# A change to a kernel

A Trainium2 kernel in Tile. Each change is traced through the code before it is run; then its result is given, and at the end why.

## The reference

~~~python
import numpy as np
import jax
import jax.numpy as jnp
def _softmax(x, axis=-1):
    return jax.nn.softmax(x, axis=axis)
def _gelu(x):
    return jax.nn.gelu(x, approximate=True)
def _silu(x):
    return jax.nn.silu(x)
def _sigmoid(x):
    return jax.nn.sigmoid(x)
def _layernorm(x, axis=-1, eps=1e-05):
    m = jnp.mean(x, axis=axis, keepdims=True)
    v = jnp.var(x, axis=axis, keepdims=True)
    return (x - m) / jnp.sqrt(v + eps)
def _scatter_add(tgt, idx, src, axis=0):
    return tgt.at[idx].add(src)
def _segment_sum(src, seg, n):
    return jax.ops.segment_sum(src, seg, n)
kernel_name = 'mk_macaron_d1_jaxref_r4_5a853a'
def setup_inputs(seed: int=0):
    np.random.seed(seed)
    _w = jnp.asarray
    def _L0_attn_setup():
        import jax, jax.numpy as jnp
        import numpy as np
        B, S, D, H = (2, 512, 256, 16)
        HD = D // H
        key = jax.random.key(seed)
        ks = jax.random.split(key, 5)
        return {'x': jax.random.normal(ks[0], (B, S, D), dtype=jnp.float32), 'qkv_w': jax.random.normal(ks[1], (3 * D, D), dtype=jnp.float32) * (1.0 / np.sqrt(D)), 'qkv_b': jax.random.normal(ks[2], (3 * D,), dtype=jnp.float32) * 0.02, 'proj_w': jax.random.normal(ks[3], (D, D), dtype=jnp.float32) * (1.0 / np.sqrt(D)), 'proj_b': jax.random.normal(ks[4], (D,), dtype=jnp.float32) * 0.02}
    _L0_attn_in = _L0_attn_setup()
    def _L0_ffn_setup():
        import jax, jax.numpy as jnp
        import numpy as np
        TOP_K = 4
        CAP_FACTOR = 4
        def swiglu(x, w1, w2, w3):
            return jax.nn.silu(x @ w1) * (x @ w3) @ w2
        key = jax.random.key(seed)
        ks = jax.random.split(key, 8)
        B, S, D, H, E = (2, 512, 256, 128, 32)
        Hs = 2 * H
        sd = lambda *sh: 1.0 / np.sqrt(sh[-2])
        x = jax.random.normal(ks[0], (B, S, D), dtype=jnp.float32)
        Wg = jax.random.normal(ks[1], (D, E), dtype=jnp.float32) * (1.0 / np.sqrt(D))
        W1 = jax.random.normal(ks[2], (E, D, H), dtype=jnp.float32) * (1.0 / np.sqrt(D))
        W3 = jax.random.normal(ks[3], (E, D, H), dtype=jnp.float32) * (1.0 / np.sqrt(D))
        W2 = jax.random.normal(ks[4], (E, H, D), dtype=jnp.float32) * (1.0 / np.sqrt(H))
        Ws1 = jax.random.normal(ks[5], (D, Hs), dtype=jnp.float32) * (1.0 / np.sqrt(D))
        Ws3 = jax.random.normal(ks[6], (D, Hs), dtype=jnp.float32) * (1.0 / np.sqrt(D))
        Ws2 = jax.random.normal(ks[7], (Hs, D), dtype=jnp.float32) * (1.0 / np.sqrt(Hs))
        return {'x': x, 'Wg': Wg, 'W1': W1, 'W2': W2, 'W3': W3, 'Ws1': Ws1, 'Ws2': Ws2, 'Ws3': Ws3}
    _L0_ffn_in = _L0_ffn_setup()
    _d = {'L0_attn_x': _L0_attn_in['x'], 'L0_attn_qkv_w': _L0_attn_in['qkv_w'], 'L0_attn_qkv_b': _L0_attn_in['qkv_b'], 'L0_attn_proj_w': _L0_attn_in['proj_w'], 'L0_attn_proj_b': _L0_attn_in['proj_b'], 'L0_ffn_Wg': _L0_ffn_in['Wg'], 'L0_ffn_W1': _L0_ffn_in['W1'], 'L0_ffn_W2': _L0_ffn_in['W2'], 'L0_ffn_W3': _L0_ffn_in['W3'], 'L0_ffn_Ws1': _L0_ffn_in['Ws1'], 'L0_ffn_Ws2': _L0_ffn_in['Ws2'], 'L0_ffn_Ws3': _L0_ffn_in['Ws3']}
    _x0 = _d['L0_attn_x']
    _d['L0_attn_x'] = jax.random.normal(jax.random.fold_in(jax.random.key(seed), 1), (1, 4096, 256), dtype=_x0.dtype)
    del _x0
    return _d
def reference(L0_attn_x, L0_attn_qkv_w, L0_attn_qkv_b, L0_attn_proj_w, L0_attn_proj_b, L0_ffn_Wg, L0_ffn_W1, L0_ffn_W2, L0_ffn_W3, L0_ffn_Ws1, L0_ffn_Ws2, L0_ffn_Ws3):
    def _L0_attn_ref(x, qkv_w, qkv_b, proj_w, proj_b):
        import jax, jax.numpy as jnp
        import numpy as np
        B, S, D, H = (2, 512, 256, 16)
        HD = D // H
        b, s, d = x.shape
        qkv = jnp.einsum('bsd,ed->bse', x, qkv_w) + qkv_b
        qkv = qkv.reshape(b, s, 3, H, HD)
        q = jnp.transpose(qkv[:, :, 0], (0, 2, 1, 3))
        k = jnp.transpose(qkv[:, :, 1], (0, 2, 1, 3))
        v = jnp.transpose(qkv[:, :, 2], (0, 2, 1, 3))
        scale = 1.0 / jnp.sqrt(jnp.asarray(HD, dtype=x.dtype))
        scores = jnp.einsum('bhqe,bhke->bhqk', q, k) * scale
        attn = jax.nn.softmax(scores, axis=-1)
        out = jnp.einsum('bhqk,bhke->bhqe', attn, v)
        out = jnp.transpose(out, (0, 2, 1, 3)).reshape(b, s, d)
        out = jnp.einsum('bsd,ed->bse', out, proj_w) + proj_b
        return out
    def _L0_ffn_ref(x, Wg, W1, W2, W3, Ws1, Ws2, Ws3):
        import jax, jax.numpy as jnp
        import numpy as np
        TOP_K = 4
        CAP_FACTOR = 4
        def swiglu(x, w1, w2, w3):
            return jax.nn.silu(x @ w1) * (x @ w3) @ w2
        B, S, D = x.shape
        E = Wg.shape[1]
        T = B * S
        xf = x.reshape(T, D)
        scores = jax.nn.softmax(xf @ Wg, axis=-1)
        weights, indices = jax.lax.top_k(scores, TOP_K)
        P = T * TOP_K
        pair_expert = indices.reshape(-1)
        pair_token = jnp.repeat(jnp.arange(T), TOP_K)
        pair_weight = weights.reshape(-1).astype(xf.dtype)
        C = CAP_FACTOR * P // E
        y = jnp.zeros_like(xf)
        for e in range(E):
            pos = jnp.nonzero(pair_expert == e, size=C, fill_value=P)[0]
            valid = pos < P
            safe = jnp.minimum(pos, P - 1)
            tok = jnp.where(valid, pair_token[safe], 0)
            w = jnp.where(valid, pair_weight[safe], 0.0)
            xg = xf[tok]
            out = swiglu(xg, W1[e], W2[e], W3[e]) * w[:, None]
            y = y.at[tok].add(out)
        z = swiglu(xf, Ws1, Ws2, Ws3)
        return (y + z).reshape(B, S, D)
    x = L0_attn_x
    x = x + 0.5 * _L0_ffn_ref(_layernorm(x, axis=-1), L0_ffn_Wg, L0_ffn_W1, L0_ffn_W2, L0_ffn_W3, L0_ffn_Ws1, L0_ffn_Ws2, L0_ffn_Ws3)
    x = x + _L0_attn_ref(_layernorm(x, axis=-1), L0_attn_qkv_w, L0_attn_qkv_b, L0_attn_proj_w, L0_attn_proj_b)
    x = x + 0.5 * _L0_ffn_ref(_layernorm(x, axis=-1), L0_ffn_Wg, L0_ffn_W1, L0_ffn_W2, L0_ffn_W3, L0_ffn_Ws1, L0_ffn_Ws2, L0_ffn_Ws3)
    return x
_drawn_inputs = setup_inputs
def setup_inputs(seed=0):
    import zlib
    import numpy as np
    out = dict(_drawn_inputs(seed))
    spreads = {}
    factors = {'L0_attn_proj_b': 3.162}
    for name, (base, spread) in spreads.items():
        noise = np.random.default_rng([zlib.crc32(name.encode()), seed]).standard_normal(out[name].shape)
        drawn = base * np.exp(spread * noise) if base else spread * noise
        out[name] = jnp.asarray(drawn.astype(out[name].dtype))
    for name, factor in factors.items():
        out[name] = (out[name] * factor).astype(out[name].dtype)
    return out
~~~

## The kernel

This version passes the check below. Parts that the changes do not touch are left out, as marked.

~~~python
from contextlib import ExitStack
import concourse.bass as bass
import concourse.tile as tile
from concourse import mybir
from concourse._compat import with_exitstack
from concourse.bass_isa import ReduceOp
from concourse.masks import make_identity, make_upper_triangular
F32 = mybir.dt.float32
I32 = mybir.dt.int32
U32 = mybir.dt.uint32
AF = mybir.ActivationFunctionType
ALU = mybir.AluOpType
AX = mybir.AxisListType
PSUM = bass.MemoryType.PSUM
DRAM = bass.MemoryType.DRAM
P = 128
T = 4096
D = 256
NT = T // P
NC = D // P
EPS = 1e-5
NH = 16
HD = 16
HP = 32
NG = NH * HP // P
HG = NH // NG
HV = HD + 1
QB = 512
QT = QB // P
NQB = T // QB
SCALE = 0.25
SAFE = 60.0
E = 32
K = 4
H = 128
HS = 256
CAP = 4 * T * K // E
S0 = 512
LOW = 256
BO = 128
NOV = 24
NOVMAX = 112
NSLOT = E * S0 + NOVMAX * BO
CLEARED = E * S0 + NOV * BO
PIECES = 24
RW = D + 2 * K
KR = K + 1
BIG = float(1 << 20)
ORDERED = {getattr(mybir.EngineType, n) for n in ("PE", "Activation", "DVE", "SP")}
# ... lines 50 to 64 left out
):
    nc = tc.nc
    const = ctx.enter_context(tc.tile_pool(name="const", bufs=1))
    dram = ctx.enter_context(tc.tile_pool(name="dram", bufs=1, space=DRAM))
    x_in = x.rearrange("b (t p) d -> p (b t) d", p=P)
    x_out = out.rearrange("b (t p) d -> p (b t) d", p=P)
    xgs = [dram.tile([NSLOT + P, RW], F32, name=f"xg{i}") for i in range(2)]
    ys = dram.tile([NSLOT + T * KR, D], F32, name="ys")
    by_token = ys[NSLOT:, :].rearrange("(t p k) d -> p t k d", p=P, k=KR)
    x1 = dram.tile([T, D], F32, name="x1")
    x1_at = x1[:].rearrange("(t p) d -> p t d", p=P)
    qd = dram.tile([NQB, NG, P, QB], F32, name="qd")
    ident = const.tile([P, P], F32, name="ident")
    make_identity(nc, ident[:])
    before = const.tile([P, P], F32, name="before")
    make_upper_triangular(nc, before[:], val=1.0, diag=False)
    ones = const.tile([P, P], F32, name="ones")
    nc.gpsimd.memset(ones[:], 1.0)
    def iota(name, shape, pattern, base, step):
        t = const.tile(shape, F32, name=name)
        nc.gpsimd.iota(
            t[:], pattern, base=base, channel_multiplier=step, allow_small_or_imprecise_dtypes=True
        )
        return t
# ... lines 89 to 93 left out
    first = const.tile([P, E], F32, name="first")
    nc.vector.tensor_scalar(first[:], iota_e[:], float(S0), None, ALU.mult)
    zeros = const.tile([P, RW], F32, name="zeros")
    nc.vector.memset(zeros[:], 0.0)
    wg_sb = const.tile([P, NC, E], F32, name="wg_sb")
    nc.scalar.dma_start(wg_sb[:], wg.rearrange("(c p) e -> p c e", p=P))
    ws13_sb = const.tile([P, NC, 2 * HS], F32, name="ws13_sb")
    nc.scalar.dma_start(ws13_sb[:], ws13.rearrange("(c p) h -> p c h", p=P))
    ws2_sb = const.tile([P, HS // P, D], F32, name="ws2_sb")
    nc.scalar.dma_start(ws2_sb[:], ws2.rearrange("(c p) d -> p c d", p=P))
    wproj_sb = const.tile([P, NG // 2, D], F32, name="wproj_sb")
# ... lines 105 to 111 left out
    bqk_sb = const.tile([P, 2 * NG], F32, name="bqk_sb")
    nc.scalar.dma_start(bqk_sb[:], bqk)
    def normalize(pool, xt, xn, n, on_act=False):
        mv = pool.tile([P, n, 2], F32, tag="mv", name="mv")
        for i in range(n):
            st = pool.tile([P, 6], F32, tag="st", name="st")
            nc.vector.bn_stats(st[:], xt[:, i, :])
            nc.vector.bn_aggr(mv[:, i, :], st[:])
        ve = pool.tile([P, n], F32, tag="ve", name="ve")
        nc.vector.tensor_scalar(ve[:], mv[:, :, 1], EPS, None, ALU.add)
        r = pool.tile([P, n], F32, tag="r", name="r")
        r2 = pool.tile([P, n], F32, tag="r2", name="r2")
# ... lines 124 to 129 left out
        for _ in range(3):
# ... lines 131 to 145 left out
    def turned(pm, xn, n, xT, copy):
        for c in range(NC):
            for i0 in range(0, n, QT):
                tp = pm.tile([P, QB], F32, tag="m", name="tp")
                for i in range(QT):
                    nc.tensor.transpose(
                        tp[:, i * P : (i + 1) * P], xn[i0 + i][:, c * P : (c + 1) * P], ident[:]
                    )
                copy(xT[:, c, i0 * P : (i0 + QT) * P], tp[:])
                yield
    class Layer:
        def __init__(self, index, keep, n, copy):
            self.index, self.n, self.copy = index, n, copy
            self.xg = xgs[index]
            self.nch = NT // n
            self.wk = keep.tile([P, NT, K], F32, name=f"wk{index}")
            self.sidx = keep.tile([P, NT, K], I32, name=f"sidx{index}")
            for name, m in (("count", E), ("held", E), ("total", 1), ("shift", E)):
                t = keep.tile([P, m], F32, name=f"{name}{index}")
                nc.vector.memset(t[:], 0.0)
                setattr(self, name, t)
            self.given = keep.tile([P, 3, self.nch, E], F32, name=f"given{index}")
        def route(self, ch, xt, pool, pm):
# ... lines 169 to 172 left out
            def tile(shape, name, dtype=F32, bufs=1):
                return pool.tile(shape, dtype, tag=name, name=name, bufs=bufs)
            def over_e(a):
                return a.unsqueeze(2).to_broadcast(shape)
            def over_t(a):
                return a.unsqueeze(1).to_broadcast(shape)
            xr = tile([P, n, RW], "xr", bufs=3 if self.index == 0 else 2)
            xT = tile([P, NC, n * P], "xT", bufs=self.nch if self.index == 0 else 1)
# ... lines 181 to 185 left out
            lg = pm.tile([P, n, E], F32, tag="m", name="lg")
# ... lines 187 to 226 left out
            pos_ps = pm.tile([P, 2, n, E], F32, tag="m", name="pos_ps")
# ... lines 228 to 268 left out
            over = tile(shape, "over")
# ... lines 270 to 308 left out
        def shared(self, ch, xt, xT, pool, pm):
            nh = HS // P
            for i0 in range(0, self.n, QT):
                hT = pool.tile([P, nh, QB], F32, tag="shT", name="shT")
                for hc in range(nh):
                    u = pool.tile([P, QB], F32, tag="u", name="u")
                    for j in range(2):
                        ps = pm.tile([P, QB], F32, tag="m", name="sh_ps")
                        h0 = j * HS + hc * P
                        for c in range(NC):
                            nc.tensor.matmul(
                                ps[:],
                                ws13_sb[:, c, h0 : h0 + P],
                                xT[:, c, i0 * P : (i0 + QT) * P],
                                start=(c == 0),
                                stop=(c == NC - 1),
                            )
                        if j == 0:
                            th = pool.tile([P, QB], F32, tag="th", name="th")
                            nc.scalar.activation(th[:], ps[:], AF.Tanh, scale=0.5)
                            nc.vector.scalar_tensor_tensor(
                                u[:], th[:], 1.0, ps[:], ALU.add, ALU.mult
                            )
                        else:
                            nc.vector.tensor_mul(hT[:, hc, :], u[:], ps[:])
                        yield
                for i in range(0, QT, 2):
                    o = pm.tile([P, 2, D], F32, tag="m", name="so")
                    for j in range(2):
                        for hc in range(nh):
                            nc.tensor.matmul(
                                o[:, j, :],
                                hT[:, hc, (i + j) * P : (i + j + 1) * P],
                                ws2_sb[:, hc, :],
                                start=(hc == 0),
                                stop=(hc == nh - 1),
                            )
                    t = i0 + i
                    nc.vector.scalar_tensor_tensor(
                        xt[:, t : t + 2, :], o[:], 0.25, xt[:, t : t + 2, :], ALU.mult, ALU.add
                    )
                    yield
            t0 = ch * self.n
            nc.sync.dma_start(by_token[:, t0 : t0 + self.n, K, :], xt[:])
        def shared_half(self, xt, xT, t0, pool, pm):
            nh = HS // P
            made = []
            for hc in range(nh):
                pair = []
                for j in range(2):
                    ps = pm.tile([P, QB], F32, tag="m", name="sh_ps")
                    h0 = j * HS + hc * P
                    for c in range(NC):
                        nc.tensor.matmul(
                            ps[:],
                            ws13_sb[:, c, h0 : h0 + P],
                            xT[:, c, :],
                            start=(c == 0),
                            stop=(c == NC - 1),
                        )
                    pair.append(ps)
                th = pool.tile([P, QB], F32, tag="th", name="th", bufs=4)
                nc.scalar.activation(th[:], pair[0][:], AF.Tanh, scale=0.5)
                made.append((th, *pair))
            yield
            hT = pool.tile([P, nh, QB], F32, tag="shT", name="shT", bufs=3)
            for hc, (th, h1, h3) in enumerate(made):
                u = pool.tile([P, QB], F32, tag="u", name="u")
                nc.vector.scalar_tensor_tensor(u[:], th[:], 1.0, h1[:], ALU.add, ALU.mult)
                nc.vector.tensor_mul(hT[:, hc, :], u[:], h3[:])
            yield
            for i in range(0, QT, 2):
                o = pm.tile([P, 2, D], F32, tag="m", name="so")
                for j in range(2):
                    for hc in range(nh):
                        nc.tensor.matmul(
                            o[:, j, :],
                            hT[:, hc, (i + j) * P : (i + j + 1) * P],
                            ws2_sb[:, hc, :],
                            start=(hc == 0),
                            stop=(hc == nh - 1),
                        )
                part = xt[:, i : i + 2, :]
                nc.vector.scalar_tensor_tensor(part, o[:], 0.25, part, ALU.mult, ALU.add)
            nc.sync.dma_start(by_token[:, t0 : t0 + QT, K, :], xt)
            yield
        def low(self, pool):
            least = pool.tile([P, 1], F32, name="least", bufs=1)
            nc.vector.tensor_reduce(least[:], self.count[:], AX.X, ALU.min)
            flag = pool.tile([P, 1], I32, name="low", bufs=1)
            nc.vector.tensor_scalar(flag[:], least[:], float(LOW), None, ALU.is_lt)
            return flag
        def clear_low(self, pool):
            n = LOW // P
            shape = [P, E, n]
            at = pool.tile(shape, F32, name="at", bufs=1)
# ... lines 405 to 411 left out
            row = pool.tile(shape, F32, name="low_row", bufs=1)
# ... lines 413 to 423 left out
            away = pool.tile([P, 1], F32, name="low_away", bufs=1)
            nc.vector.tensor_scalar(away[:], iota_p[:], float(NSLOT), None, ALU.add)
            rowi = pool.tile([P, E * n], I32, name="low_rowi", bufs=1)
# ... lines 427 to 436 left out
        def experts(self, low=None):
            if low is not None:
                few = nc.values_load(low[0:1, 0:1], min_val=0, max_val=1)
                with tc.If(few > 0), tc.tile_pool(name="low", bufs=1) as pool:
                    self.clear_low(pool)
            with (
                tc.tile_pool(name=f"expert{self.index}", bufs=3, reuse_waits="tile") as pool,
                tc.tile_pool(name=f"ps_t{self.index}", bufs=2, space=PSUM) as ps_t,
                tc.tile_pool(name=f"ps_h{self.index}", bufs=4, space=PSUM) as ps_h,
                tc.tile_pool(name=f"ps_o{self.index}", bufs=2, space=PSUM) as ps_o,
# ... lines 447 to 460 left out
        def share_out(self, pool, pm, scratch):
            def tile(n, name, dtype=F32, pool=pool):
                name = f"{name}_{self.index}"
                return pool.tile([P, n], dtype, tag=name, name=name, bufs=1)
            self.wrow = tile(NOVMAX, "wrow", I32)
            self.eb = tile(NOVMAX, "eb")
            self.more = tile(1, "more", I32)
            nc.vector.tensor_scalar(self.more[:], self.total[:], float(NOV), None, ALU.is_gt)
            whole = tile(1, "whole", I32, scratch)
            nc.vector.tensor_copy(whole[:], iota_p[:])
            nc.vector.tensor_scalar(
                whole[:], whole[:], E.bit_length() - 1, None, ALU.arith_shift_right
            )
            mod = tile(1, "mod", F32, scratch)
            nc.vector.tensor_copy(mod[:], whole[:])
            nc.vector.tensor_scalar(mod[:], mod[:], -float(E), iota_p[:], ALU.mult, ALU.add)
            expert_of = tile(P, "expert_of", F32, scratch)
            nc.vector.tensor_scalar(expert_of[:], ones[:], mod[:], None, ALU.mult)
            halves = []
            nch = P // E
            for h in range(self.nch // nch):
                columns = tile(3, f"columns{h}")
                for i in range(3):
                    tp = pm.tile([P, P], F32, tag="m", name="given_ps")
                    part = self.given[:, i, h * nch : (h + 1) * nch, :]
                    nc.tensor.transpose(tp[:], part.rearrange("p c e -> p (c e)"), ident[:])
                    nc.vector.tensor_copy(columns[:, i : i + 1], tp[:, 0:1])
                end = tile(1, f"end{h}")
                nc.vector.tensor_add(end[:], columns[:, 0:1], columns[:, 1:2])
                member = tile(NOVMAX, f"member{h}")
                inside = tile(NOVMAX, "inside", F32, scratch)
                nc.vector.tensor_scalar(member[:], iota_b[:], columns[:, 0:1], None, ALU.is_ge)
                nc.vector.tensor_scalar(inside[:], iota_b[:], end[:], None, ALU.is_lt)
                nc.vector.tensor_mul(member[:], member[:], inside[:])
                halves.append((member, columns))
            ps = pm.tile([P, NOVMAX], F32, tag="m", name="eb_ps")
            for h, (member, _) in enumerate(halves):
                nc.tensor.matmul(
                    ps[:],
                    expert_of[:],
                    member[:],
                    start=(h == 0),
                    stop=(h == len(halves) - 1),
                )
            nc.vector.tensor_copy(self.eb[:], ps[:])
            nc.vector.tensor_scalar(
                self.wrow[:], self.eb[:], float(P), iota_p[:], ALU.mult, ALU.add
            )
            self.halves = halves
        def clear_rest(self, pool, ps_t, halves):
            nch = P // E
            taken = pool.tile([P, nch, E], F32, tag="taken", name="taken", bufs=1)
# ... lines 513 to 519 left out
            tp = ps_t.tile([P, P], F32, tag="tp", name="taken_ps")
            nc.tensor.transpose(tp[:], taken[:].rearrange("p c e -> p (c e)"), ident[:])
            ps = ps_t.tile([P, NOVMAX], F32, tag="tp", name="limit_ps")
            for h, (member, columns) in enumerate(halves):
                limit = pool.tile([P, 1], F32, tag="limit", name="limit", bufs=1)
# ... lines 525 to 532 left out
            full = pool.tile([P, NOVMAX], F32, tag="full", name="full", bufs=1)
            nc.vector.tensor_scalar(full[:], iota_b[:], float(BO), iota_p[:], ALU.mult, ALU.add)
            row = pool.tile([P, NOVMAX], F32, tag="row", name="row", bufs=1)
# ... lines 536 to 539 left out
            away = pool.tile([P, 1], F32, tag="away", name="away", bufs=1)
            nc.vector.tensor_scalar(away[:], iota_p[:], float(NSLOT), None, ALU.add)
            rowi = pool.tile([P, NOVMAX], I32, tag="rowi", name="rowi", bufs=1)
# ... lines 543 to 552 left out
            def weights(i):
                if i < len(blocks):
                    made.append(self.load_weights(*blocks[i], pool))
            def rows(i):
                if i < len(blocks):
                    made[i].update(self.load_rows(*blocks[i], pool))
# ... lines 559 to 572 left out
        def load_weights(self, kind, i, pool):
            tag = "w" if kind == "expert" else "wb"
            w = pool.tile([P, 2 * NC * H + D], F32, tag=tag, name=tag, bufs=4)
# ... lines 576 to 585 left out
        def load_rows(self, kind, i, pool):
# ... lines 587 to 591 left out
            xb = pool.tile([P, n, RW], F32, tag=tag, name=tag)
# ... lines 593 to 598 left out
        def turn(self, b, pool, ps_t):
            n, xb = b["n"], b["xb"]
            xT = pool.tile([P, NC, S0], F32, tag="xT", name="xT", bufs=2)
            for c in range(NC):
                tp = ps_t.tile([P, S0], F32, tag="tp", name="xbt_ps")
# ... lines 604 to 611 left out
            pair = pool.tile([P, S0 // P, K], F32, tag="pair", name="pair")
# ... lines 613 to 615 left out
            to = pool.tile([P, S0 // P], F32, tag="to", name="to")
            nc.vector.tensor_reduce(to[:, :n], pair[:, :n], AX.X, ALU.add)
            toi = pool.tile([P, S0 // P], I32, tag="toi", name="toi", bufs=12)
# ... lines 619 to 623 left out
        def first_half(self, b, pool, ps_h):
            w, xT, n = b["w"], b["xT"], b["n"]
            h = []
            for j in range(2):
                ps = ps_h.tile([P, S0], F32, tag="h", name="h")
# ... lines 629 to 637 left out
            s1 = pool.tile([P, S0], F32, tag="s1", name="s1", bufs=2)
            nc.scalar.activation(s1[:, : n * P], h[0][:, : n * P], AF.Silu)
            hT = pool.tile([P, S0], F32, tag="hT", name="hT", bufs=2)
            nc.vector.tensor_mul(hT[:, : n * P], s1[:, : n * P], h[1][:, : n * P])
            b["hT"] = hT
        def second_half(self, b, pool, ps_o):
            w2, hT, n = b["w"][:, 2 * NC * H :], b["hT"], b["n"]
            yb = pool.tile([P, S0 // P, D], F32, tag="yb", name="yb", bufs=6)
            group = f"send{self.index}"
            for i0 in range(0, n, 2):
                m = min(2, n - i0)
                o = ps_o.tile([P, 2, D], F32, tag="o", name="o")
# ... lines 650 to 666 left out
        def finished(self, pool, t, xt):
            y = pool.tile([P, KR, D], F32, tag="y", name="y")
            nc.sync.dma_start(y[:], by_token[:, t, :, :])
            self.add_up(y, t, xt)
        def add_up(self, y, t, xt):
            for k in range(K):
                nc.vector.scalar_tensor_tensor(
                    xt,
                    y[:, k, :],
                    self.wk[:, t, k : k + 1],
                    y[:, K, :] if k == 0 else xt,
                    ALU.mult,
                    ALU.add,
                )
    def first_front(layer, keep):
        n = layer.n
        with (
            tc.tile_pool(name="front", bufs=2) as pool,
            tc.tile_pool(name="ps_f", bufs=8, space=PSUM) as pm,
            tc.manual_schedule(engines=ORDERED),
        ):
            rows = 8
            zero = pool.tile([P, rows * RW], F32, name="zero", bufs=1)
            nc.vector.memset(zero[:], 0.0)
            nch = layer.nch
            xts = [
                pool.tile([P, n, D], F32, tag="x", name="xt", bufs=nch) for _ in range(nch)
            ]
            def load(ch, m):
                for i in range(0, n, m):
                    t = ch * n + i
                    nc.sync.dma_start(xts[ch][:, i : i + m, :], x_in[:, t : t + m, :])
# ... lines 699 to 713 left out
            xTs = []
            def go_on(ch, pieces):
                for _ in range(pieces):
                    next(routes[ch])
            turns = NC * n // QT
            def norm(ch):
                go_on(ch, 2)
                xTs.append(layer.xT)
            def halves():
                for h in range(NT // QT):
                    ch, i = divmod(h, n // QT)
                    yield layer.shared_half(
                        xts[ch][:, i * QT : (i + 1) * QT, :],
                        xTs[ch][:, :, i * QB : (i + 1) * QB],
                        h * QT,
                        pool,
                        pm,
                    )
            half = halves()
            late = []
            def finish():
                while late:
                    next(late.pop(0))
# ... lines 737 to 765 left out
    def projections(layer, side):
        keep, kT, v = side
        norm = keep.tile([P, 2, NQB], F32, name="norm")
        sums = keep.tile([P, NC, NQB], F32, name="sums")
        with (
            tc.tile_pool(name="proj", bufs=2, reuse_waits="tile") as pool,
            tc.tile_pool(name="ps_p", bufs=8, space=PSUM) as pm,
            tc.manual_schedule(engines=ORDERED),
        ):
            wqk_sb = pool.tile([P, NC, 2 * NG * P], F32, name="wqk_sb", bufs=1)
# ... lines 776 to 778 left out
            wv_sb = pool.tile([P, NC, NH, HD], F32, name="wv_sb", bufs=1)
# ... lines 780 to 786 left out
            bv_sb = pool.tile([P, NH, HP], F32, name="bv_sb", bufs=1)
# ... lines 788 to 790 left out
            bproj_sb = pool.tile([P, D], F32, name="bproj_sb", bufs=1)
            nc.scalar.dma_start(bproj_sb[:], bproj.to_broadcast([P, D]))
            nc.vector.memset(v[:, :, :, HD : HD + 1], 1.0)
            def fetch(t):
                y = pool.tile([P, KR, D], F32, tag="y", name="y", bufs=6)
                nc.sync.dma_start(y[:], by_token[:, t, :, :])
                return y
            ys_of = {}
            def begin(c):
                xt = pool.tile([P, QT, D], F32, tag="x", name="xt")
# ... lines 801 to 804 left out
                xn = pool.tile([P, QT, D], F32, tag="xn", name="xn")
# ... lines 806 to 813 left out
            def queries_or_keys(c, i, xT):
                squares = []
                for g in range(NG):
                    ps = pm.tile([P, QB], F32, tag="m", name="qk_ps")
# ... lines 818 to 826 left out
                    if i == 0:
                        q = pool.tile([P, QB], F32, tag="q", name="q", bufs=3)
# ... lines 829 to 834 left out
                    sq = pool.tile([P, QB], F32, tag="sq", name="sq", bufs=2 * NG - 2)
# ... lines 836 to 838 left out
            def norms(c, i, squares):
                ps = pm.tile([P, QB], F32, tag="m", name="sq_ps")
                for g in range(NG):
                    nc.tensor.matmul(
                        ps[g * HP : (g + 1) * HP, :],
                        of_head2,
                        squares[g][:],
                        start=True,
                        stop=True,
                    )
                nc.vector.tensor_reduce(norm[:, i, c : c + 1], ps[:], AX.X, ALU.max)
            def values(c, xT):
                for t in range(0, QT, 2):
                    ps = pm.tile([P, 2, D], F32, tag="m", name="v_ps")
# ... lines 853 to 871 left out
            for c in range(NQB):
                xT = pool.tile([P, NC, QB], F32, tag="xT", name="xT")
# ... lines 874 to 884 left out
            most = small.tile([P, 3], F32, name="most")
            nc.vector.tensor_reduce(most[:, 0:2], norm[:], AX.X, ALU.max)
            mean_in = small.tile([P, NC], F32, name="mean_in")
            nc.vector.tensor_reduce(mean_in[:], sums[:], AX.X, ALU.add)
            nc.vector.tensor_scalar(mean_in[:], mean_in[:], 1.0 / T, None, ALU.mult)
            ps = pm.tile([P, NG], F32, tag="m", name="kmean_ps")
# ... lines 891 to 899 left out
            mean = small.tile([P, NG], F32, name="mean")
            nc.vector.tensor_add(mean[:], ps[:], bqk_sb[:, NG:])
            nc.vector.tensor_mul(mean[:], mean[:], mean[:])
            ps = pm.tile([P, 1], F32, tag="m", name="mean_ps")
# ... lines 904 to 912 left out
            bound = small.tile([P, 2], F32, name="bound")
# ... lines 914 to 917 left out
            top = small.tile([P, 2], F32, name="top")
            nc.gpsimd.partition_all_reduce(top[:], bound[:], P, ReduceOp.max)
            shift = small.tile([P, 1], F32, name="shift")
            nc.vector.tensor_scalar(shift[:], top[:, 0:1], -1.0, SAFE, ALU.mult, ALU.add)
            nc.vector.tensor_scalar(shift[:], shift[:], 0.0, -4 * SAFE, ALU.min, ALU.max)
            low = small.tile([P, 1], F32, name="low")
            nc.vector.tensor_sub(low[:], shift[:], top[:, 1:2])
            within = small.tile([P, 1], F32, name="within")
            nc.vector.tensor_scalar(within[:], low[:], -SAFE, None, ALU.is_ge)
            flag = small.tile([P, 1], I32, name="flag")
# ... lines 928 to 931 left out
    def take_maxima(kT):
        with (
            tc.tile_pool(name="maxima", bufs=2, reuse_waits="tile") as pool,
            tc.tile_pool(name="ps_x", bufs=3, space=PSUM) as ps_x,
        ):
            for b in range(NQB):
                for g in range(NG):
                    q = pool.tile([P, QB], F32, tag="q", name="q")
                    nc.sync.dma_start(q[:], qd[b, g])
                    for t in range(QT):
                        neg = pool.tile([P, P], F32, tag="neg", name="neg")
                        nc.gpsimd.memset(neg[:], 0.0)
                        for j in range(HG):
                            rows = slice(j * HP, (j + 1) * HP)
                            part = pool.tile([P, NQB // 2], F32, tag="part", name="part")
                            for i in range(NQB // 2):
                                ps = ps_x.tile([P, 2, QB], F32, tag="s", name="max_ps")
                                for a in range(2):
                                    k0 = (2 * i + a) * QB
                                    nc.tensor.matmul(
                                        ps[:, a, :],
                                        q[rows, t * P : (t + 1) * P],
                                        kT[rows, g, k0 : k0 + QB],
                                        start=True,
                                        stop=True,
                                    )
                                nc.vector.tensor_reduce(
# ... lines 959 to 961 left out
                            nc.vector.tensor_reduce(
                                neg[:, col : col + 1], part[:], AX.X, ALU.max, negate=True
                            )
                        tp = ps_x.tile([P, P], F32, tag="m", name="neg_ps", bufs=1)
                        nc.tensor.transpose(tp[:], neg[:], ident[:])
                        cols = slice(t * P, (t + 1) * P)
                        nc.vector.tensor_add(q[:, cols], q[:, cols], tp[:])
                    nc.sync.dma_start(qd[b, g], q[:])
    class Banks:
        RING = 6
        def __init__(self, pool):
            self.all = pool.tile([P, self.RING + 2, QB], F32, name="banks")
            self.next = 0
            self.turn = 0
            self.lent = 0
        def acc(self):
            return self.all[:, self.RING + self.turn, :]
        def other(self):
            return self.RING + 1 - self.turn
        def tile(self, shape, dtype, tag, name):
            self.lent = 1
            bank = self.all[:, self.other(), :]
            n = 1
            for m in shape[1:]:
                n *= m
            names = "abcd"[: len(shape) - 1]
            sizes = dict(zip(names, shape[1:]))
            return bank[:, :n].rearrange(f"p ({' '.join(names)}) -> p {' '.join(names)}", **sizes)
        def scores(self):
            n = HG
            banks, runs = [], []
            if not self.lent:
                banks.append(self.other())
                runs.append([0])
                n -= 1
            self.lent = max(0, self.lent - 1)
            ring = [(self.next + i) % self.RING for i in range(n)]
            self.next = (self.next + n) % self.RING
            for i, k in enumerate(ring):
                banks.append(k)
                if i >= 2 and len(runs[-1]) == 1 and k == ring[i - 1] + 1:
                    runs[-1].append(len(banks) - 1)
                else:
                    runs.append([len(banks) - 1])
            return banks, runs
    def attention(layer, kT, v, shift, keep):
        steps = [(b, g, t) for b in range(NQB) for g in range(NG) for t in range(NT)]
        later = {}
        qs, xs, outs = {}, {}, {}
        with (
            tc.tile_pool(name="attend", bufs=2, reuse_waits="tile") as pool,
            tc.tile_pool(name="ps_a", bufs=1, space=PSUM) as ps_a,
            tc.manual_schedule(engines=ORDERED),
        ):
            pm = Banks(ps_a)
            nc.vector.memset(pm.all[:, Banks.RING :, :], 0.0)
            def load_queries(b, g):
                q = pool.tile([P, QB], F32, tag="q", name="q", bufs=3)
                nc.sync.dma_start(q[:], qd[b, g])
                qs[b, g] = q
            def shift_queries(b, g):
                q = qs[b, g]
                nc.vector.tensor_scalar(q[:], q[:], shift[:], None, ALU.add)
            def load_x(b):
                xs[b] = pool.tile([P, QT, D], F32, tag="x", name="xq")
                nc.sync.dma_start(xs[b][:], x1_at[:, b * QT : (b + 1) * QT, :])
            def scores(b, g, t):
# ... lines 1029 to 1039 left out
                ex = pool.tile([P, HG, QB], F32, tag="ex", name="ex", bufs=3)
# ... lines 1041 to 1045 left out
                return ex
            def values(n, b, g, t, ex):
                acc = pm.acc()
                for j in range(HG):
# ... lines 1050 to 1062 left out
            def divide(n, b, g, acc):
                o = pool.tile([P, QB], F32, tag="o", name="o")
                nc.vector.tensor_copy(o[:], acc)
                den = pool.tile([P, QB], F32, tag="den", name="den", bufs=1)
                nc.vector.stream_shuffle(den[:], o[:], [HD] * HP)
                nc.vector.reciprocal(den[:], den[:])
                if g % 2 == 0:
                    both = pool.tile([P, QB], F32, tag="both", name="both", bufs=3)
                    outs[b, g // 2] = both
                    nc.vector.scalar_tensor_tensor(
                        both[:], o[:], low_half[:], den[:], ALU.mult, ALU.mult
                    )
                else:
                    both = outs[b, g // 2]
                    nc.vector.scalar_tensor_tensor(
                        o[:], o[:], low_half[:], den[:], ALU.mult, ALU.mult
                    )
                    nc.vector.stream_shuffle(den[:], o[:], [(i + HD) % HP for i in range(HP)])
                    nc.vector.tensor_add(both[:], both[:], den[:])
                if g == NG - 1:
                    for i in range(0, QT, 2):
                        at(n + 5 + i, lambda i=i: project_out(b, i))
                    free = [
                        m
                        for m in range(n + 9, n + 1 + NG * NT)
                        if 3 <= (m - n - 1) % NT <= 24 and (m - n - 1) % 3 == 0
                    ]
                    for m, f in zip(free, front(b)):
                        at(m, f)
            def at(n, f):
                later.setdefault(n, []).append(f)
            def front(b):
                made = {}
                def piece():
                    if "it" not in made:
                        made["it"] = both()
                    next(made["it"], None)
                def both():
                    xt = xs[b]
                    yield from layer.route(b, xt, pool, pm)
                    if b == NQB - 1:
                        layer.share_out(keep, pm, pool)
                    yield from layer.shared(b, xt, layer.xT, pool, pm)
                return [piece] * PIECES
            def project_out(b, i):
                pr = pm.tile([P, 2, D], F32, tag="m", name="pr_ps")
                for a in range(2):
                    for h in range(NG // 2):
                        nc.tensor.matmul(
                            pr[:, a, :],
                            outs[b, h][:, (i + a) * P : (i + a + 1) * P],
                            wproj_sb[:, h, :],
                            start=(h == 0),
                            stop=(h == NG // 2 - 1),
                        )
                part = xs[b][:, i : i + 2, :]
                nc.vector.tensor_add(part, part, pr[:])
            load_queries(0, 0)
            shift_queries(0, 0)
            load_x(0)
            for i in range(CLEARED // P):
                at(
                    i + 1,
                    lambda i=i: nc.sync.dma_start(
                        xgs[1][i * P : (i + 1) * P, :], zeros[:]
                    ),
                )
            at(0, lambda: nc.vector.memset(zeros[:], 0.0))
            for n, (b, g, t) in enumerate(steps):
                if t == 0 and n + NT < len(steps):
                    nb, ng, _ = steps[n + NT]
                    at(n + 2, lambda nb=nb, ng=ng: load_queries(nb, ng))
# ... lines 1135 to 1139 left out
            for n, step in enumerate(steps):
                if n + ahead < len(steps):
                    parts[n + ahead] = scores(*steps[n + ahead])
                values(n, *step, parts.pop(n))
# ... lines 1144 to 1146 left out
    of_head = const.tile([P, HG, HP // HG], F32, name="of_head")
    nc.gpsimd.memset(of_head[:], 1.0)
    for base, step, sign in ((0, -HP, 1), (HD - 1, HP, -1)):
        nc.gpsimd.affine_select(
            of_head[:],
            of_head[:],
            pattern=[[step, HG], [0, HP // HG]],
            compare_op=ALU.is_ge,
            fill=0.0,
# ... lines 1156 to 1159 left out
    rows = const.tile([P, HG], F32, name="rows")
    nc.gpsimd.memset(rows[:], 1.0 / SCALE)
    nc.gpsimd.affine_select(
        rows[:],
        rows[:],
        pattern=[[-HP, HG]],
        compare_op=ALU.is_equal,
        fill=0.0,
# ... lines 1168 to 1170 left out
    behind = const.tile([P, 1], F32, name="behind")
    nc.vector.tensor_reduce(behind[:], rows[:], AX.X, ALU.add)
    low_half = const.tile([P, 1], F32, name="low_half")
    nc.vector.tensor_reduce(low_half[:], of_head[:, :, 0], AX.X, ALU.add)
    with tc.tile_pool(name="keep0", bufs=1) as keep:
        layer = Layer(0, keep, 2 * QT, nc.scalar.copy)
        low = first_front(layer, keep)
        layer.experts(low)
        side = ctx.enter_context(tc.tile_pool(name="side", bufs=1, side="right"))
        with tc.tile_pool(name="kv", bufs=1, side="right", reuse_waits="tile") as kv:
            kT = kv.tile([P, NG, T], F32, name="kT")
            v = kv.tile([P, NT, NH, HV], F32, name="v")
# ... lines 1183 to 1189 left out
    with (
        tc.tile_pool(name="last", bufs=6, reuse_waits="tile") as pool,
        tc.manual_schedule(engines=ORDERED),
    ):
        ready = []
        for t in range(NT):
            xt = pool.tile([P, D], F32, tag="x", name="xt")
# ... lines 1197 to 1202 left out
_OUTS = [((1, T, D), "float32")]
# ... lines 1204 to 1211 left out
    def by_partition(a):
        return a.reshape(E, NC, P, H).transpose(0, 2, 1, 3).reshape(E, P, NC * H)
# ... lines 1214 to 1227 left out
def kernel(**inputs):
# ... lines 1229 to 1236 left out
    for name, a in laid_out.items():
        a = _np.ascontiguousarray(a)
        arrays[f"in_{name}_dram"] = a
        args.append(
            nc.dram_tensor(
# ... lines 1242 to 1244 left out
    for i, (shape, dtype) in enumerate(_OUTS):
        dt = _mybir.dt.from_np(_np.dtype(dtype))
        args.append(nc.dram_tensor(f"out_{i}_dram", shape, dt, kind="ExternalOutput").ap())
# ... lines 1248 to 1253 left out
~~~

## The check

Each version is built for the chip and then run in the instruction-level simulator with its race detector on. The run must end, and the outputs must be finite and agree with the reference within bounds. A version can fail by a data race, a semaphore race, a deadlock, NaN or inf, wrong values, a read of memory that it has not written, or a refusal by the build. The simulator fills memory that was never written with NaN and refuses most reads of bytes that still belong to an earlier tile. Tile gives a tile its slot at its first write; tiles of one tag take their slots in the order in which the code first writes them, while other ready work may be reordered; a deadlock over slots is found when the kernel is built. The race detector takes semaphore waits and drains, with what follows from them, as order. Queue order serves between TensorE's matmuls and transposes, except in the row-tile case below; on another engine it does not order a compute instruction's write after an earlier compute instruction's read, whatever the distance. It also counts as data races, when nothing orders them, two engines on one PSUM bank and 32-partition quadrant, reads included; two matmuls from different row tiles of one tiling mode into one bank and quadrant; and two Pool instructions in which different Q7 cores both read or both write the same 16 partitions, the cores being counted from each operand's start partition. A wait on an engine's compute instruction covers its earlier compute instructions. Most reads of SBUF or PSUM bytes last written under another tensor's name are refused, padding included.

## Change 1, to the kernel above

~~~diff
--- before.py
+++ after.py
@@ -42,6 +42,7 @@
 NOVMAX = 112
 NSLOT = E * S0 + NOVMAX * BO
 CLEARED = E * S0 + NOV * BO
+LATER = (3, 4, 5, 6)
 PIECES = 24
 RW = D + 2 * K
 KR = K + 1
@@ -73,6 +74,7 @@
     by_token = ys[NSLOT:, :].rearrange("(t p k) d -> p t k d", p=P, k=KR)
     x1 = dram.tile([T, D], F32, name="x1")
     x1_at = x1[:].rearrange("(t p) d -> p t d", p=P)
+    xTd = dram.tile([len(LATER), P, NC * QB], F32, name="xTd")
     qd = dram.tile([NQB, NG, P, QB], F32, name="qd")
     ident = const.tile([P, P], F32, name="ident")
     make_identity(nc, ident[:])
@@ -350,7 +352,7 @@
                     yield
             t0 = ch * self.n
             nc.sync.dma_start(by_token[:, t0 : t0 + self.n, K, :], xt[:])
-        def shared_half(self, xt, xT, t0, pool, pm):
+        def shared_half(self, xt, xT, t0, pool, pm, bufs=3):
             nh = HS // P
             made = []
             for hc in range(nh):
@@ -367,11 +369,11 @@
                             stop=(c == NC - 1),
                         )
                     pair.append(ps)
-                th = pool.tile([P, QB], F32, tag="th", name="th", bufs=4)
+                th = pool.tile([P, QB], F32, tag="th", name="th", bufs=2 * bufs - 2)
                 nc.scalar.activation(th[:], pair[0][:], AF.Tanh, scale=0.5)
                 made.append((th, *pair))
             yield
-            hT = pool.tile([P, nh, QB], F32, tag="shT", name="shT", bufs=3)
+            hT = pool.tile([P, nh, QB], F32, tag="shT", name="shT", bufs=bufs)
             for hc, (th, h1, h3) in enumerate(made):
                 u = pool.tile([P, QB], F32, tag="u", name="u")
                 nc.vector.scalar_tensor_tensor(u[:], th[:], 1.0, h1[:], ALU.add, ALU.mult)
@@ -973,6 +975,7 @@
             self.all = pool.tile([P, self.RING + 2, QB], F32, name="banks")
             self.next = 0
             self.turn = 0
+            self.over = False
             self.lent = 0
         def acc(self):
             return self.all[:, self.RING + self.turn, :]
@@ -980,7 +983,9 @@
             return self.RING + 1 - self.turn
         def tile(self, shape, dtype, tag, name):
             self.lent = 1
-            bank = self.all[:, self.other(), :]
+            if self.over:
+                self.next = (self.next + 1) % (self.RING + 2)
+            bank = self.all[:, self.next if self.over else self.other(), :]
             n = 1
             for m in shape[1:]:
                 n *= m
@@ -1079,7 +1084,7 @@
                     )
                     nc.vector.stream_shuffle(den[:], o[:], [(i + HD) % HP for i in range(HP)])
                     nc.vector.tensor_add(both[:], both[:], den[:])
-                if g == NG - 1:
+                if g == NG - 1 and b < NQB - 1:
                     for i in range(0, QT, 2):
                         at(n + 5 + i, lambda i=i: project_out(b, i))
                     free = [
@@ -1100,9 +1105,13 @@
                 def both():
                     xt = xs[b]
                     yield from layer.route(b, xt, pool, pm)
-                    if b == NQB - 1:
-                        layer.share_out(keep, pm, pool)
-                    yield from layer.shared(b, xt, layer.xT, pool, pm)
+                    if b not in LATER:
+                        yield from layer.shared(b, xt, layer.xT, pool, pm)
+                    elif b < NQB - 2:
+                        nc.sync.dma_start(x1_at[:, b * QT : (b + 1) * QT, :], xt[:])
+                        nc.sync.dma_start(
+                            xTd[b - LATER[0]], layer.xT[:].rearrange("p c q -> p (c q)")
+                        )
                 return [piece] * PIECES
             def project_out(b, i):
                 pr = pm.tile([P, 2, D], F32, tag="m", name="pr_ps")
@@ -1144,6 +1153,49 @@
             for n in sorted(later):
                 for f in later[n]:
                     f()
+            pm.over = True
+            last = NQB - 1
+            layer.copy = nc.scalar.copy
+            halves = {}
+            def half(b, xt, xT):
+                halves[b] = layer.shared_half(xt, xT, b * QT, pool, pm, bufs=2)
+            half(last - 1, xs[last - 1][:], layer.xT)
+            for b in LATER[:-1]:
+                both = pool.tile([P, HG, QB], F32, tag="ex", name="ex", bufs=3)
+                n = NC * QB
+                flat = both[:].rearrange("p j q -> p (j q)")
+                nc.sync.dma_start(flat[:, :n], xTd[b - LATER[0]])
+                x_of = flat[:, n:].rearrange("p (t d) -> p t d", t=QT)
+                nc.sync.dma_start(x_of, x1_at[:, b * QT : (b + 1) * QT, :])
+                half(b, x_of, flat[:, :n].rearrange("p (c q) -> p c q", c=NC))
+            def go_on(b, pieces=1):
+                for _ in range(pieces):
+                    next(halves[b])
+            go_on(last - 1, 2)
+            for i in range(0, QT, 2):
+                project_out(last, i)
+            route = layer.route(last, xs[last], pool, pm)
+            next(route)
+            next(route)
+            go_on(last - 1)
+            go_on(LATER[0])
+            for _ in range(NC + 1):
+                next(route)
+            go_on(LATER[0])
+            go_on(LATER[1])
+            for _ in range(3):
+                next(route)
+            go_on(LATER[0])
+            for _ in range(2):
+                next(route)
+            half(last, xs[last][:], layer.xT)
+            rest = [*LATER[1:-1], last]
+            go_on(rest[0])
+            layer.share_out(keep, pm, pool)
+            for b, after in zip(rest, rest[1:]):
+                go_on(after, 2)
+                go_on(b)
+            go_on(rest[-1])
     of_head = const.tile([P, HG, HP // HG], F32, name="of_head")
     nc.gpsimd.memset(of_head[:], 1.0)
     for base, step, sign in ((0, -HP, 1), (HD - 1, HP, -1)):
~~~

### Trace

1. Hunks.
- `LATER = (3, 4, 5, 6)`: blocks whose shared expert is deferred.
- `xTd`: DRAM tile [4, 128, 1024]; rows 0..2 are used.
- `shared_half(..., bufs=3)`: `th` gets `2*bufs-2` slots, `shT` gets `bufs`; the default keeps 4 and 3 in `first_front`.
- `Banks.over`: once set, `tile()` walks `self.next` over all 8 banks of `banks`.
- `divide`: block 7 no longer schedules `project_out` or `front`.
- `front.both`: blocks 0..2 run `shared`; 3..5 store `xt` to `x1` and `xT` to `xTd`; 6 stores nothing.
- Tail: halves for 6, 3, 4, 5, 7 interleaved with `project_out(7)`, `route(7)` and `share_out`; tags `ex`, `th`, `u`, `shT`, `xT`, `x`.

2. Space and slot counts. The tail passes `bufs=2`: `th` 2 and `shT` 2, equal to the pool default that `shared` uses for the same tags. `ex` is [P, 4, 512] f32, 2048 elements; `flat[:, :1024]` holds xT and `flat[:, 1024:]` is 4 × 256. Three tiles take three slots, and no new SBUF is added.

3. DRAM round trip. `xTd[0..2]` and `x1_at` rows of blocks 3..5 are written in `both()` and read in the tail, under the same tile names, so Tile draws the waits. `load_x(b)` read those `x1` rows earlier, and the store depends on `xs[b]`, which that load filled. The stores run in the piece that exhausts `route`; 24 pieces formerly covered `route` plus the 6 yields of `shared`, so they are reached. `xTd[3]` is never read.

4. Does `front(6)` finish before the tail? `divide` for b=6, g=3 has n near 895. `free` takes m−n−1 from 8 to 127 with residue mod 32 in 3..24 and a multiple of 3: about 28 values, the 24th at an offset near 108, so m is near 1004, below 1024. `layer.xT` at `half(last - 1, ...)` is therefore block 6's tile. When `divide` itself is called is left out.

5. Tag `xT` has one slot for index 1. In the tail, block 6's xT is read only in piece 1 of its half, issued by `go_on(last - 1, 2)` before `route(7)` begins. The slot frees without a cycle. `half(last, ...)` is called after the turns, so it takes block 7's xT.

6. Banks are views of one tile, so a reused bank is overwritten in code order; nothing holds it for a later reader. Piece 1 of a half takes 4 banks (h1, h3 per hc), read in piece 2. Write the allocations as numbers; allocation k and k+8 share a bank.
- half 6 piece 1: 1–4; piece 2 reads them at once.
- `project_out(7, 0)`, `(7, 2)`: 5, 6, consumed inside.
- two `next(route)`: `first_front.norm` runs `go_on(ch, 2)` before its turns, which suggests normalize pieces with no bank; the lines are left out.
- half 6 piece 3: 7, 8. Half 3 piece 1: 9–12.
- `NC + 1` = 3 route pieces: two `tp` (n=4, one per c) 13, 14, and probably `lg` 15.
- half 3 piece 2 reads 9–12; bank of 9 returns at 17, not yet reached.

7. The tight window. Half 4 piece 1 takes 16–19; its piece 2 is `go_on(rest[0])`, with `rest = [4, 5, 7]`. In between lie 3 route pieces, half 3 piece 3 (two `so`), and 2 route pieces. Bank of 16 returns at 24, so at most 4 allocations fit. Printed in `route`: `lg` and `pos_ps` only. With `pos_ps` and two `so` the count is 3, or 4 if `lg` falls here. If `lg` is 15, its bank returns at 23; the window uses 20, 21, 22, so 23 is first taken by `share_out`. `pos_ps` at 20 or 22 returns at 28 or later, inside `share_out`, after route's pieces. Any further `pm.tile` calls in lines 187–308 are left out.

8. Is `route(7)` run to its end? The tail calls `next(route)` 2+3+3+2 = 10 times with no default. Fewer yields raise StopIteration in the build; more yields, or code after the tenth, leave the scatter of block 7 unissued. The bound from the passing code is route yields + 6 ≤ about 24, which does not decide it. The yields are left out; this step stays open.

9. `share_out`: `self.nch // nch` = 8 // 4 = 2 halves, 6 `given_ps` each copied at once, then `eb_ps`, copied at once. No half has banks pending, since half 4 piece 2 ran just before. It reads `given` and `total` after route's tenth piece.

10. Closing loop: `go_on(5, 2)`, `go_on(4)` piece 3, `go_on(7, 2)`, `go_on(5)` piece 3, `go_on(7)` piece 3. Each half gets exactly 3 `next` calls for 3 yields: 6 (2+1), 3 (1+1+1), 4 (1+1+1), 5 (2+1), 7 (2+1). All eight blocks write `by_token[..., K, :]`.

11. Slots under the ordered queues. `th` (2): each piece 1 writes two on ACT; half 4's wait for half 3's readers, issued earlier on DVE by the `go_on(LATER[0])` just before. Half 5's follow half 4 piece 2, half 7's follow half 5 piece 2. `shT` (2): hT6, hT3, hT4, hT5, hT7; hT4 needs hT6 (piece 3 done), hT5 needs hT3 (done), hT7 needs hT4, whose piece 3 precedes `go_on(7, 2)`. `ex`: the three loads wait only on the last attention reads. No wait points forward.

12. Values. `xs[6]` holds x after `project_out(6)`; the tail updates `xs[7]` by `project_out` before `route(7)` and adds the shared term in half 7 last. Tag `x` has 2 slots, holding 6 and 7; no ninth load exists. Stored `xt` for 3..5 precedes the shared term, as half needs. The 0.25 factor matches `shared`.

13. PSUM access. Accumulators in banks 6, 7 are copied by `tensor_copy(o[:], acc)` in the last two calls of `divide`, issued before the tail; the rotation's writes there are WAR on the same tile. Each `sh_ps` group starts with `start=(c == 0)`; the `so` groups j=0, 1 run one after the other in disjoint columns, and the Trainium skill, PSUM — Partial Sum Buffer, states that such a start clears bits, not data. ACT reads h1 and DVE reads it later through `th`; the tracker serializes same-bank pairs within the tensor. Each DVE op has one PSUM input: `ps`-like h1, h3 or `o`. `nc.scalar.copy` reads PSUM and writes SBUF, legal for ScalarE.

14. Weighing. No printed line gives a fault. Open points rest on left-out lines of `route`: the yield count (step 8) and extra bank allocations (step 7), either giving wrong values or a build error. The riskiest new access is half 4's banks 16–19 held across five route pieces; `go_on(rest[0])` placed before `layer.share_out` closes it with 3 or 4 allocations between. The forecast is a pass.

Verdict before the run: it passes the check (chance of passing: 70 in 100).

### Result

The version passed the check. It also gave the right result on a Trainium2 chip.

## Why change 1 passed

A near version gave wrong values:

~~~text
output 0 (1, 4096, 256): relative error 1.098e-01 (under 2e-2 is asked for); farthest at (0, 2056, 202): -0.5520369410514832 for 2.4945361614227295
~~~

From that version to this one:

~~~diff
--- before.py
+++ after.py
@@ -1189,8 +1189,8 @@
             for _ in range(2):
                 next(route)
-            layer.share_out(keep, pm, pool)
             half(last, xs[last][:], layer.xT)
             rest = [*LATER[1:-1], last]
             go_on(rest[0])
+            layer.share_out(keep, pm, pool)
             for b, after in zip(rest, rest[1:]):
                 go_on(after, 2)
~~~

The weakest place is `Banks.tile` once `pm.over = True`. It returns a view of the single tile `banks` and steps `self.next` modulo `self.RING + 2` = 8. By the code, nothing holds a bank for a later reader: the eighth allocation after it overwrites it, and since all views belong to one tile, the write is ordered and no race is reported.

Piece 1 of `shared_half` leaves h1 and h3 for both `hc` in four banks until piece 2 reads them. At most four allocations may lie between the two pieces. Half 4 has the longest such window, from `go_on(LATER[1])` to `go_on(rest[0])`, holding two `so` tiles and the tiles of five `route` pieces, whose lines are partly left out.

`share_out` takes seven banks: 2 × 3 `given_ps` and one `eb_ps`. The near version called it inside the window, which then held at least nine allocations, so the `[P, P]` tiles `given_ps` overwrote the first 128 columns of all four pending banks before piece 2 read h1 in `scalar_tensor_tensor` and h3 in `tensor_mul(hT[:, hc, :], u[:], h3[:])`. The message agrees: finite wrong values, farthest at row 2056, and block 4 covers rows 2048 to 2559, of which those 128 columns hold rows 2048 to 2175. Issuing `go_on(rest[0])` before `layer.share_out(keep, pm, pool)` drains those banks first. The chip run also gave the right result.

The trace in hindsight. Step 7 decided it, with step 9: it counted half 4's window, limit four allocations, and step 14 named the order of `go_on(rest[0])` and `layer.share_out` as the closing line, which is the line the near version moved. One detail of step 7 is false: with `lg` at 15, `share_out` takes allocations 23 to 29, so a `pos_ps` at 22 returns at 30, in piece 1 of half 5 and not inside `share_out`; that is still after the pieces of `route`, so the conclusion stands. Steps 4, 6, 7 and 8 rested on left-out lines: the call of `divide`, and the places of `lg` and `pos_ps` among the pieces of `route`, which were guessed. The pass settles both open doubts: ten `next(route)` calls issue what block 7 needs, and no unseen allocation in `route` overwrites a pending bank.

To carry over. Where PSUM banks are handed out in rotation as views of one tile and generator pieces are interleaved by hand, count the allocations between each bank's write and its last read against the ring size. With all matmuls in one row tile and each bank's group already stopped, as in this tail, an overrun gives ordered overwrites and wrong values, not a race report.
